# Graph convolution, linear attention and expert mixture over 6250 nodes

A Trainium2 kernel in raw Bass, and a series of changes to it. Each change is traced through the code, then its result is given.

The kernel is written per engine, and counting semaphores order everything across the sync, gpsimd, scalar, tensor and vector queues. Node tiles (49 of up to 128 rows) are normalised, transposed and stored to `xtd`, and a table `tbl` is gathered edge by edge in 98 windows of 16 columns, where the vector engine keeps running maxima in `stm` and running sums in `sts`. Sync stores each half window to the scratch arrays, while three passes of attention work are slotted between the window steps. Afterwards gpsimd gathers each node's result into `got`, and the expert layers run over twelve groups of four tiles and a last group of one. Most ring semaphores start at a nonzero count, so that `done(n)` and `free(n)` name the producer and the release of slot n.

## The inputs

The reference program's inputs, by name, type and shape:

~~~text
x: float32 [6250, 256]
src: int32 [200000]
dst: int32 [200000]
edge_weight1: float32 [200000, 1]
L0_gnn_W_bases: float32 [256, 128]
L0_gnn_W_comb: float32 [256, 96]
L0_gnn_b_comb: float32 [96]
L0_gnn_conv_bias: float32 [256]
L0_gnn_gn_weight: float32 [256]
L0_gnn_gn_bias: float32 [256]
L0_gnn_gn_mean_scale: float32 [256]
L0_mix_t: float32 [4]
L0_mix_w_qkv: float32 [256, 384]
L0_mix_mem_kv: float32 [2, 4, 32, 4]
L0_mix_w_out: float32 [128, 256]
L0_mix_b_out: float32 [256]
L0_mix_g_out: float32 [256]
L0_mix_g_pre: float32 [256]
L0_ffn_Wr: float32 [256, 8]
L0_ffn_br: float32 [8]
L0_ffn_W1: float32 [8, 256, 256]
L0_ffn_b1: float32 [8, 256]
L0_ffn_g1: float32 [8, 256]
L0_ffn_be1: float32 [8, 256]
L0_ffn_m1: float32 [8, 256]
L0_ffn_v1: float32 [8, 256]
L0_ffn_W2: float32 [8, 256, 256]
L0_ffn_b2: float32 [8, 256]
L0_ffn_g2: float32 [8, 256]
L0_ffn_be2: float32 [8, 256]
L0_ffn_m2: float32 [8, 256]
L0_ffn_v2: float32 [8, 256]
L0_ffn_Wo: float32 [8, 256, 256]
L0_ffn_bo: float32 [8, 256]
~~~

## The kernel

This version passes the check below. Parts that the changes do not touch are left out, as marked.

~~~python
from contextlib import ExitStack
import concourse.bass as bass
from concourse import mybir
F32 = mybir.dt.float32
I32 = mybir.dt.int32
ALU = mybir.AluOpType
ACT = mybir.ActivationFunctionType
AX = mybir.AxisListType
N = 6250
E = 200000
D = 256
P = 128
KD = D // P
NT = -(-N // P)
LAST = N - (NT - 1) * P
HEADS, BASES, AGGS = 8, 4, 3
F = D // HEADS
BF = BASES * F
KC = BASES * AGGS
CW = HEADS * KC
AH, AD, MEM = 4, 32, 4
HID = AH * AD
EX = 8
LN_EPS, GN_EPS, BN_EPS = 1e-5, 1e-5, 1e-3
BIG = 3.0e38
FAR = 1.0e9
U = 16
HW = U // 2
WIN = -(-E // (P * U))
T = WIN * U
RW = BF + 4
ST = AGGS * BF
FULL = E // T
REST = E - FULL * T
LB = 125
NB = E // LB
LP = 100
LC = NB // LP
PAIRS = NT // 2
PASS = PAIRS + 1
PLAIN = WIN - 3 * PASS
UNITS = 2 * PASS
GT = 4
GN = GT * P
GROUPS = NT // GT
ROUNDS = EX + 1
RING2 = 2
def done(n):
    return n + 1 + RING2
def free(n):
    return n + 1
class Chain:
    def __init__(self, eng, sem):
        self.eng, self.sem, self.base, self.n = eng, sem, 0, 0
    def __call__(self, ins):
        ins.then_inc(self.sem, 1)
        self.n += 1
        self.eng.wait_ge(self.sem, self.base + self.n)
    def mark(self, ins):
        ins.then_inc(self.sem, 1)
        self.n += 1
    def enter(self, i, per):
        self.start, self.per = self.base + self.n, per
        self.base, self.n = self.start + i * per, 0
    def leave(self, times):
        assert self.n == self.per, (self.n, self.per)
        self.base, self.n = self.start + times * self.per, 0
def bcast(ap, shape):
    return ap.broadcast_to(shape)
def program(nc, a, y, scratch):
    ctx = ExitStack()
    with ctx:
        def sb(name, shape, dt=F32):
            return ctx.enter_context(nc.sbuf_tensor(name, shape, dt))
        def sem(name):
            return ctx.enter_context(nc.semaphore(name))
        X = sb("X", [P, NT * D])
# ... lines 78 to 81 left out
        OH = -(-NT * LB // 64) * 64
# ... lines 83 to 89 left out
        GS = 2 * RW
# ... lines 91 to 93 left out
        TB = sb("TB", [P, NT * RW])
        TB3 = TB[:, :].rearrange("p (i f) -> p i f", f=RW)
        CB = sb("CB", [P, NT * CW])
        bn_x = CB[:, 0:NT * 6].rearrange("p (i f) -> p i f", f=6)
        CB3 = CB[:, :].rearrange("p (i f) -> p i f", f=CW)
        AUX = sb("AUX", [P, 3 * EX * KD * D])
# ... lines 100 to 134 left out
        GR = 7
# ... lines 136 to 138 left out
        EW = [AUX[:, n * EX * KD * D:(n + 1) * EX * KD * D].rearrange("p (e k n) -> p e k n", e=EX, k=KD)
# ... lines 140 to 189 left out
        bank = [ctx.enter_context(nc.psum_tensor(f"bank{n}", [P, 512], F32)) for n in range(8)]
# ... lines 191 to 196 left out
        def row_of(v):
            return v.partition_broadcast(P)
        s_pad = sem("s_pad"); s_lk = sem("s_lk")
        XCH = 4
# ... lines 201 to 230 left out
        CONST = 7
        block = ctx.enter_context(nc.Block())
        @block.sync
        def _(sp):
            with nc.allow_non_contiguous_dma(reason="one edge of each block"):
                sp.dma_start(lk[:, :], dst1.rearrange("(p c j) -> p c j", c=LC, j=LB)[:, :, LB - 1]).then_inc(s_lk, 16)
            tiles = (NT - 1) // XCH
            for n in range(XCH):
                sp.dma_start(X3[:, n * tiles:(n + 1) * tiles, :],
                             x_in[n * tiles * P:(n + 1) * tiles * P, :].rearrange("(i p) d -> p i d", p=P)).then_inc(s_x[n], 16)
            sp.wait_ge(s_pad, 5)
            sp.dma_start(X3[0:LAST, NT - 1, :], x_in[(NT - 1) * P:N, :]).then_inc(s_x[XCH], 16)
            even = FULL // 16 * 16
            for n, (v, at) in enumerate(((dst1, dst_all[:, 1:T + 1]), (src1, idx_all[:, 0:T]))):
                sp.dma_start(at[0:even, :], v[0:even * T].rearrange("(p t) -> p t", t=T)).then_inc(s_runs, 16)
                sp.dma_start(at[even:FULL, :], v[even * T:FULL * T].rearrange("(p t) -> p t", t=T)).then_inc(s_runs, 16)
                sp.dma_start(at[FULL:FULL + 1, 0:REST], v[FULL * T:E].rearrange("(p t) -> p t", p=1)).then_inc(s_runs, 16)
# ... lines 248 to 250 left out
            with sp.Fori(0, PAIRS) as i:
                for h in range(2):
                    sp.wait_ge(s_xt, done(i * 2 + h))
                    sp.dma_start(xtd[bass.ds((i * 2 + h) * P, P), :], xt[:, h, :, :].rearrange("p k n -> p (k n)")).then_inc(s_xst[h], 16)
            sp.wait_ge(s_xt, done(NT - 1))
            sp.dma_start(xtd[(NT - 1) * P:NT * P, :], xt[:, 0, :, :].rearrange("p k n -> p (k n)")).then_inc(s_xst[0], 16)
            sp.wait_ge(s_eTs, 1)
            sp.dma_start(e_d[1:NT * P + 1, :].rearrange("(i p) a -> i (p a)", p=P), endsT[:, :]).then_inc(s_ed, 16)
# ... lines 259 to 264 left out
            def window(w):
                for h in range(2):
                    sp.wait_ge(s_max, w * U + (h + 1) * HW + U)
                    sp.wait_ge(s_sum, w * U + (h + 1) * HW + U)
                    for to, ring_, c in ((W_run[0], stm, BF), (W_run[1], sts, 2 * BF)):
                        sp.dma_start(to[:, bass.ds(w * (U * c) + h * HW * c, HW * c)],
                                     ring_[:, h * HW:(h + 1) * HW, :].rearrange("p a b -> p (a b)")).then_inc(s_out[h], 16)
            def load_tile(n, ti, h):
                sp.wait_ge(s_pu, free(n))
                sp.dma_start(xl[:, h, :, :].rearrange("p k n -> p (k n)"), xtd[bass.ds(ti * P, P), :]).then_inc(s_xl[h], 16)
            sp.wait_ge(s_xst[0], 16 * PASS)
            sp.wait_ge(s_xst[1], 16 * PAIRS)
            for ps in range(3):
                with sp.Fori(0, PAIRS) as i:
                    for h in range(2):
                        load_tile(i * 2 + (ps * UNITS + h), i * 2 + h, h)
                    window(i + ps * PASS)
                load_tile(ps * UNITS + NT - 1, NT - 1, 0)
                window(ps * PASS + PAIRS)
            with sp.Fori(3 * PASS, WIN) as w:
                window(w)
# ... lines 286 to 289 left out
            def store(g, b, first, n=GT):
                sp.wait_ge(s_acc, (g + 1) * (ROUNDS * GT) + GT)
                if n == GT:
                    sp.dma_start(y[bass.ds(g * GN, GN), :].rearrange("(s p) d -> p s d", p=P), acc[:, b, :, :]).then_inc(s_y[b], 16)
                else:
                    sp.dma_start(y[(NT - 1) * P:N, :], acc[0:LAST, b, 0, :]).then_inc(s_y[b], 16)
            with sp.Fori(0, GROUPS // 2 - 1) as i:
                store(i * 2, 0, None)
                store(i * 2 + 1, 1, None)
            store(GROUPS - 2, 0, None)
            store(GROUPS - 1, 1, None)
            store(GROUPS, 0, None, 1)
            sp.wait_ge(s_y[0], 16 * (GROUPS // 2 + 1))
            sp.wait_ge(s_y[1], 16 * (GROUPS // 2))
        @block.gpsimd
        def _(pool):
            pool.iota(iota[:, :], pattern=[[1, P]], base=0, channel_multiplier=0).then_inc(s_con, 1)
            pool.iota(node[:, :], pattern=[[P, NT]], base=0, channel_multiplier=1).then_inc(s_con, 1)
            pool.memset(ident[:, :], 0.0).then_inc(s_mask, 1)
            pool.memset(ones[:, :], 1.0).then_inc(s_con, 1)
            pool.wait_ge(s_con, 3)
            pool.wait_ge(s_mask, 1)
            pool.affine_select(out=upto[:, :], in_=ones[:, :], compare_op=ALU.is_ge, fill=0.0, base=0,
                               pattern=[[1, P]], channel_multiplier=-1).then_inc(s_con, 1)
            pool.affine_select(out=ident[:, :], in_=ident[:, :], compare_op=ALU.not_equal, fill=1.0, base=0,
                               pattern=[[-1, P]], channel_multiplier=1).then_inc(s_con, 1)
            pool.affine_select(out=ones_last[:, :], in_=ones[:, :], compare_op=ALU.is_ge, fill=0.0, base=LAST - 1,
                               pattern=[[0, P]], channel_multiplier=-1).then_inc(s_con, 1)
            pool.memset(TB3[:, :, BF + 1:RW], 0.0).then_inc(s_con, 1)
            for n, name in enumerate(("L0_gnn_conv_bias", "L0_gnn_gn_weight", "L0_gnn_gn_bias", "L0_gnn_gn_mean_scale")):
                pool.dma_start(rows[:, n, :], row_of(a[name])).then_inc(s_wide, 16)
            pool.dma_start(b_comb[:, :], row_of(a["L0_gnn_b_comb"])).then_inc(s_wide, 16)
            pool.dma_start(b_r[:, :], row_of(a["L0_ffn_br"])).then_inc(s_wide, 16)
            pool.wait_ge(s_bidx, 1)
            for i in range(NT):
                pool.indirect_dma_start(out=blk[:, i, :], out_offset=None, in_=dst_blocks,
                                        in_offset=bass.IndirectOffsetOnAxis(ap=bidx[:, i:i + 1], axis=0)).then_inc(s_blk, 16)
            pool.wait_ge(s_ed, 32)
            pool.wait_ge(s_nix, 1)
            pool.indirect_dma_start(out=col[:, 3:4], out_offset=None, in_=e_d[:, :],
                                    in_offset=bass.IndirectOffsetOnAxis(ap=nidx[:, 0:1], axis=0)).then_inc(s_en, 16)
            pool.wait_ge(s_tbl, 16)
            pool.dma_start(b_out, row_of(a["L0_mix_b_out"])).then_inc(s_wide, 16)
            pool.dma_start(g_out, row_of(a["L0_mix_g_out"])).then_inc(s_wide, 16)
            with pool.Fori(0, WIN) as w:
                for u in range(U):
                    if u % HW == 0:
                        pool.wait_ge(s_iw, w * 2 + u // HW + 1)
                    if u % 4 == 0:
                        pool.wait_ge(s_max, w * U + u + 4)
                        pool.wait_ge(s_sum, w * U + u + 4)
                        pool.sem_inc(s_seen, 1)
                    pool.indirect_dma_start(out=ring[:, u, 0:RW], out_offset=None, in_=tbl[:, :],
                                            in_offset=bass.IndirectOffsetOnAxis(ap=iw[:, u:u + 1], axis=0)).then_inc(s_g[u], 16)
            pool.wait_ge(s_iw, 2 * WIN + 2)
            pool.wait_ge(s_out[0], 32 * WIN)
            pool.wait_ge(s_out[1], 32 * WIN)
            pool.wait_ge(s_fz, 1)
            at = bass.IndirectOffsetOnAxis(ap=fidx[:, 0:1], axis=0)
            parts = ((Wd[0], 0, BF), (Wd[1], BF, ST))
            for wd, c0, c1 in parts:
                pool.indirect_dma_start(out=fix[:, c0:c1], out_offset=None, in_=wd[:, :], in_offset=at,
                                        bounds_check=E - 1, oob_is_err=False).then_inc(s_fixg, 16)
            pool.wait_ge(s_fix, 3)
            for wd, c0, c1 in parts:
                pool.indirect_dma_start(out=wd[:, :], out_offset=at, in_=fix[:, c0:c1], in_offset=None,
                                        bounds_check=E - 1, oob_is_err=False).then_inc(s_fixs, 16)
            pool.wait_ge(s_fixs, 32)
            for i in range(NT):
                if i >= GR:
                    pool.wait_ge(s_pr, done(i - GR))
                for wd, c0, c1 in parts:
                    pool.indirect_dma_start(out=got[:, i % GR, c0:c1], out_offset=None, in_=wd[:, :],
                                            in_offset=bass.IndirectOffsetOnAxis(ap=pos[:, i:i + 1], axis=0)).then_inc(s_gf[i % GR], 16)
        @block.scalar
        def _(act):
            act.dma_start(wb[:, :, :], a["L0_gnn_W_bases"].rearrange("(k p) n -> p k n", p=P)).then_inc(s_w, 16)
            act.dma_start(wc[:, :, 0:CW], a["L0_gnn_W_comb"].rearrange("(k p) n -> p k n", p=P)).then_inc(s_w, 16)
            wq = a["L0_mix_w_qkv"].rearrange("(k p) n -> p k n", p=P)
            act.dma_start(wc[:, :, CW:CW + 2 * HID], wq[:, :, HID:3 * HID]).then_inc(s_w, 16)
            act.dma_start(wc[:, :, CW + 2 * HID:CW + 3 * HID], wq[:, :, 0:HID]).then_inc(s_w, 16)
            act.dma_start(wo[:, :], a["L0_mix_w_out"]).then_inc(s_w, 16)
            act.dma_start(wr[:, :, :], a["L0_ffn_Wr"].rearrange("(k p) n -> p k n", p=P)).then_inc(s_w, 16)
# ... lines 373 to 386 left out
            act.activation(tb_, ta, ACT.Sqrt).then_inc(s_q2, 1)
            act.wait_ge(s_q1, 2)
            act.activation(tb_, ta, ACT.Sqrt).then_inc(s_q2, 1)
            def tile_a(n, i, h):
                act.wait_ge(s_tr, done(n))
                act.wait_ge(s_bs, free(n))
                act.wait_ge(s_xst[h], i * 16)
                act.activation(xt[:, h, :, :].rearrange("p k n -> p (k n)"), bank[5 * h][:, 0:D], ACT.Copy).then_inc(s_xt, 1)
            def tile_b(n, h):
                act.wait_ge(s_bs, done(n))
                act.activation(TB3[:, bass.ds(n, 1), 0:BF].rearrange("p a f -> p (a f)"), bank[1 + h][:, 0:BF], ACT.Copy).then_inc(s_tb, 1)
            with act.Fori(0, PAIRS) as i:
                for h in range(2):
                    tile_a(i * 2 + h, i, h)
                for h in range(2):
                    tile_b(i * 2 + h, h)
            tile_a(NT - 1, PAIRS, 0)
            tile_b(NT - 1, 0)
            act.wait_ge(s_q1, 3)
            act.activation(tb_, ta, ACT.Sqrt).then_inc(s_q2, 1)
            act.wait_ge(s_runs, 16 * 7)
            act.wait_ge(s_pad, 5)
            for h in range(2):
                act.copy(iw[:, h * HW:(h + 1) * HW], idx_all[:, h * HW:(h + 1) * HW]).then_inc(s_iw, 1)
            act.wait_ge(s_bnv, 1)
            act.activation(bnt[:, :, :].rearrange("p a b -> p (a b)"), bns[:, :, :].rearrange("p a b -> p (a b)"), ACT.Sqrt).then_inc(s_bnq, 1)
            def window(w, hook):
                for u in range(U):
                    act.wait_ge(s_g[u], w * 16 + 16)
                    act.activation(ring[:, u, RW:RW + BF], ring[:, u, 0:BF], ACT.Copy, scale=ring[:, u, BF:BF + 1]).then_inc(s_prod, 1)
                    if u % HW == HW - 1:
                        h = u // HW
                        act.copy(iw[:, h * HW:(h + 1) * HW], idx_all[:, bass.ds(w * U + U + h * HW, HW)]).then_inc(s_iw, 1)
                    if hook:
                        hook(u)
            def pass_c(n, h, s, last=False):
                R = LAST if last else P
                if s == 1:
                    act.wait_ge(s_pu, done(n + UNITS))
                    act.wait_ge(s_cx, free(n))
                    act.activation(vs[0:R, h, 0:HID], bank[5 + h][0:R, 0:HID], ACT.Copy, scale=rn[0:R, bass.ds(n, 1)])
                if s == 3:
                    act.wait_ge(s_kt, done(n))
                    act.activation(ek[0:R, h, :], kt[0:R, h, :], ACT.Exp).then_inc(s_ek, 2 if last else 1)
            def pass_d(n, h, s, last=False):
                inc = 2 if last else 1
                if s == 1:
                    act.wait_ge(s_qd, done(n))
                    act.wait_ge(s_qn, free(n))
                    act.activation(eq[:, h, :], qd[:, h, :], ACT.Exp, scale=rn[:, bass.ds(n, 1)]).then_inc(s_eq, inc)
                if s == 4:
                    act.wait_ge(s_qT, done(n))
                    act.wait_ge(s_mx, free(n))
                    act.activation(qT[:, h, :], bank[4 * h][:, 0:P], ACT.Copy).then_inc(s_qTc, inc)
                if s == 6:
                    act.wait_ge(s_mo, done(n))
                    act.activation(xs[:, h, :], mo[:, h, :], ACT.Square,
                                   accum_out=cf[:, h, 0:1]).then_inc(s_act, 1)
                    act.wait_ge(s_act, n + 1)
                    act.activation(cf[:, h, 1:2], cf[:, h, 0:1], ACT.Sqrt).then_inc(s_nr, inc)
            with act.Fori(0, PASS) as w:
                window(w, None)
            act.wait_ge(s_em, 1)
            act.activation(mkm[:, 0:MEM], mk[:, 0, :], ACT.Exp, bias=col[:, 8:9]).then_inc(s_em, 1)
            act.wait_ge(s_emT, 1)
            act.activation(mT[:, 0:2 * P], bank[6][0:MEM, 0:2 * P], ACT.Copy).then_inc(s_emc, 1)
            with act.Fori(0, PAIRS) as i:
                window(i + PASS, lambda u: pass_c(i * 2 + u // HW, u // HW, u % HW))
            window(PASS + PAIRS, lambda u: pass_c(NT - 1, 0, u, True) if u < HW else None)
            act.wait_ge(s_cT, 1)
            act.activation(diag[:, :], bank[7][:, 256:384], ACT.Copy).then_inc(s_cTc, 1)
            act.wait_ge(s_m2, 1)
            act.activation(m2[:, :], bank[7][:, 0:D], ACT.Copy).then_inc(s_m2c, 1)
            with act.Fori(0, PAIRS) as i:
                window(i + 2 * PASS, lambda u: pass_d(i * 2 + u // HW, u // HW, u % HW))
# ... lines 462 to 464 left out
            def h_out(n, b):
                act.wait_ge(s_ph, done(n))
                act.activation(H3[:, bass.ds(n, 1), :].rearrange("p a f -> p (a f)"), bank[1 + b][:, 0:D], ACT.Copy).then_inc(s_h, 1)
            with act.Fori(0, PAIRS) as i:
                for b in range(2):
                    h_out(i * 2 + b, b)
            h_out(NT - 1, 0)
            def square(n, b):
                act.wait_ge(s_hc, n + 1)
                act.wait_ge(s_vr, free(n))
                act.activation(sq[:, b, :], H3[:, bass.ds(n, 1), :].rearrange("p a f -> p (a f)"), ACT.Square).then_inc(s_sq, 1)
# ... lines 476 to 480 left out
            act.activation(gnt[:, :], gnc[:, :], ACT.Sqrt).then_inc(s_gr, 1)
            def front_sqrt(n, b):
                act.wait_ge(s_f1, done(n))
                act.activation(cf[:, b, 2:3], cf[:, b, 1:2], ACT.Sqrt).then_inc(s_f2, 1)
            def front_out(n, b, gb, s):
                act.wait_ge(s_f4, done(n))
                act.activation(xg[:, gb, :, s * P:(s + 1) * P], bank[6][:, 0:D].rearrange("p (k n) -> p k n", k=KD),
                               ACT.Copy).then_inc(s_f5, 1)
            def evac(l, g, e, gb, w):
                src, sL, hb, sh, sN = ((0, s_L1, h1, s_h1, s_L2), (2, s_L2, h2, s_h2, s_L3))[l]
                q2 = g * (2 * EX) + 2 * e
                for m in range(KD):
                    act.wait_ge(sL, q2 + m + 5)
                    if m == 0 and l == 0:
                        act.wait_ge(s_L2, q2 + 2)
                    if m == 0 and l == 1:
                        act.wait_ge(s_L3, g * (ROUNDS * GT) + e * GT + (GT if e >= 2 else 0))
                    act.activation(hb[:, e % 2, m, 0:w], bank[src + m][:, 0:w], ACT.Relu,
                                   bias=bnb[:, l, e * KD + m:e * KD + m + 1], scale=bns[:, l, e * KD + m:e * KD + m + 1]).then_inc(sh, 1)
            def group(g, gb, w, nxt, n_next):
                ng = w // P
                evac(0, g, 0, gb, w)
                for e in range(EX):
                    if e == 0:
                        act.wait_ge(s_lm, g + 1)
                        act.activation(lg[:, 0:ng, :], lg[:, 0:ng, :], ACT.Exp).then_inc(s_le, 1)
                    if e == 1:
                        act.wait_ge(s_wT, g + 1)
                        act.activation(wT[:, 0:w], bank[7][0:EX, 0:w], ACT.Copy).then_inc(s_wTc, 1)
                    if e + 1 < EX:
                        evac(0, g, e + 1, gb, w)
                    evac(1, g, e, gb, w)
                    if 3 <= e < 3 + n_next:
                        front_out(nxt * GT + e - 3, (e - 3) % 2, 1 - gb, e - 3)
                    if e < n_next:
                        front_sqrt(nxt * GT + e, e % 2)
            for s in range(GT):
                front_sqrt(s, s % 2)
                front_out(s, s % 2, 0, s)
            with act.Fori(0, GROUPS // 2 - 1) as i:
                group(i * 2, 0, GN, i * 2 + 1, GT)
                group(i * 2 + 1, 1, GN, i * 2 + 2, GT)
            group(GROUPS - 2, 0, GN, GROUPS - 1, GT)
            group(GROUPS - 1, 1, GN, GROUPS, 1)
            group(GROUPS, 0, P, None, 0)
        @block.tensor
        def _(pe):
            for s in (s_tr, s_bs, s_pu, s_cx, s_qT, s_mx, s_ph, s_vr, s_f4):
                pe.sem_inc(s, RING2)
            pe.sem_inc(s_L1, 4)
            pe.sem_inc(s_L2, 4)
            pe.sem_inc(s_L3, 2 * GT)
            pe.wait_ge(s_con, CONST)
            pe.wait_ge(s_oh, 2)
            for c in range(LC):
                mm = pe.matmul(bank[3][:, 0:NT], oh_lo[:, c, :], oh_hi[:, c, :], start=(c == 0), stop=(c == LC - 1))
            mm.then_inc(s_hist, 1)
            pe.wait_ge(s_hists, 1)
# ... lines 539 to 541 left out
            def turn(n, h):
                pe.wait_ge(s_xs, done(n))
                pe.wait_ge(s_xt, free(n))
                for k in range(KD):
                    mm = pe.transpose(bank[5 * h][:, k * P:(k + 1) * P], xs[:, h, k * P:(k + 1) * P], ident[:, :])
                mm.then_inc(s_tr, 1)
            def base(n, h):
                pe.wait_ge(s_xt, done(n))
                pe.wait_ge(s_tb, free(n))
                for k in range(KD):
                    mm = pe.matmul(bank[1 + h][:, 0:BF], xt[:, h, k, :], wb[:, k, :], start=(k == 0), stop=(k == KD - 1))
                mm.then_inc(s_bs, 1)
# ... lines 554 to 568 left out
            pe.matmul(bank[0][:, 0:P], ones[:, :], diag[:, :], start=True, stop=True).then_inc(s_Bw, 1)
            def unit(ps, i, h, parts, inc=1):
                pe.wait_ge(s_xl[h], i * 16 + 16 * (ps * (PAIRS if h else PASS) + 1))
                for to, c0, c1 in parts:
                    for k in range(KD):
                        mm = pe.matmul(bank[to + h][:, 0:c1 - c0], xl[:, h, k, :], wc[:, k, c0:c1], start=(k == 0), stop=(k == KD - 1))
                mm.then_inc(s_pu, inc)
            pe.wait_ge(s_tb, done(NT - 1))
            pe.wait_ge(s_mask, 3)
# ... lines 578 to 588 left out
            pe.transpose(bank[6][0:MEM, 0:P], mkm[:, 0:MEM], ident[:, :])
            pe.transpose(bank[6][0:MEM, P:2 * P], mk[:, 1, :], ident[:, :]).then_inc(s_emT, 1)
            pe.wait_ge(s_emc, 1)
            pe.wait_ge(s_mem, 1)
            pe.matmul(bank[3][:, 0:HID + 1], mT[:, 0:P], mT[:, P:2 * P + 1], start=True, stop=False)
            def ctx_mm(n, h, last=False):
                R = LAST if last else P
                pe.wait_ge(s_ek, done(n))
                pe.matmul(bank[3][:, 0:HID + 1], ek[0:R, h, :], vs[0:R, h, :], start=False, stop=last).then_inc(s_cx, 2 if last else 1)
            def kv(n, i, h, inc=1):
                pe.wait_ge(s_kt, free(n))
                pe.wait_ge(s_ek, free(n))
                unit(1, i, h, ((1, CW, CW + HID), (5, CW + HID, CW + 2 * HID)), inc)
# ... lines 602 to 613 left out
            pe.wait_ge(s_m2c, 1)
            def q_mm(n, i, h, inc=1):
                pe.wait_ge(s_qd, free(n))
                unit(2, i, h, ((1, CW + 2 * HID, CW + 3 * HID),), inc)
            def mix(n, h, inc=1):
                pe.wait_ge(s_qn, done(n))
                pe.wait_ge(s_qTc, free(n))
                pe.transpose(bank[4 * h][:, 0:P], qn[:, h, :], ident[:, :]).then_inc(s_qT, inc)
                pe.wait_ge(s_qTc, done(n))
                pe.wait_ge(s_mo, free(n))
                pe.matmul(bank[5 + h][:, 0:D], qT[:, h, :], m2[:, :], start=True, stop=True).then_inc(s_mx, inc)
            pe.wait_ge(s_kt, done(NT))
            pe.wait_ge(s_ek, done(NT))
# ... lines 627 to 632 left out
            mix(NT - 1, 0, 2)
            pe.wait_ge(s_max, WIN * U + U)
            pe.wait_ge(s_sum, WIN * U + U)
            for n in range(AGGS):
                mm = pe.transpose(bank[4][:, n * P:(n + 1) * P], stm[:, U - 1, :] if n == 0 else sts[:, U - 1, (n - 1) * BF:n * BF], ident[:, :])
# ... lines 638 to 644 left out
            def add_up(n, b):
                pe.wait_ge(s_pr, done(n))
                pe.wait_ge(s_h, free(n))
                for k in range(KC):
                    mm = pe.matmul(bank[1 + b][:, 0:D], ident[:, :], prod[:, b, k, :], start=(k == 0), stop=(k == KC - 1))
                mm.then_inc(s_ph, 1)
            def sum_nodes(n, start=False, stop=False):
                pe.wait_ge(s_h, done(n))
                return pe.matmul(bank[3][:, 0:D], ones[:, :], H3[:, bass.ds(n, 1), :].rearrange("p a f -> p (a f)"), start=start, stop=stop)
# ... lines 654 to 664 left out
            def sum_squares(n, b, w, start=False, stop=False):
                pe.wait_ge(s_sq, done(n))
                pe.matmul(bank[4][:, 0:D], w, sq[:, b, :], start=start, stop=stop).then_inc(s_vr, 1)
# ... lines 668 to 673 left out
            def front_turn(n, b):
                pe.wait_ge(s_f3, done(n))
                pe.wait_ge(s_f5, done(n - 1))
                for k in range(KD):
                    mm = pe.transpose(bank[6][:, k * P:(k + 1) * P], xf[:, b, k * P:(k + 1) * P], ident[:, :])
                mm.then_inc(s_f4, 1)
            def layer(l, g, e, gb, w):
                q2 = g * (2 * EX) + 2 * e
                sL, sE = ((s_L1, s_h1), (s_L2, s_h2))[l]
                for m in range(KD):
                    pe.wait_ge(sE, q2 + m + 3)
                    if l == 1 and m == 0:
                        pe.wait_ge(s_h1, q2 + 2 + 4)
                    for k in range(KD):
                        rhs = xg[:, gb, k, 0:w] if l == 0 else h1[:, e % 2, k, 0:w]
                        mm = pe.matmul(bank[2 * l + m][:, 0:w], EW[l][:, e, k, m * P:(m + 1) * P], rhs, start=(k == 0), stop=(k == KD - 1))
                    mm.then_inc(sL, 1)
            def layer3(g, e, w):
                pe.wait_ge(s_h2, g * (2 * EX) + 2 * e + 2 + 4)
                ng = w // P
                for s in range(ng):
                    r = g * (ROUNDS * GT) + e * GT + s
                    if s % 2 == 0:
                        pe.wait_ge(s_acc, r + 2)
                    for k in range(KD):
                        mm = pe.matmul(bank[4 + s // 2][:, s % 2 * D:(s % 2 + 1) * D], h2[:, e % 2, k, s * P:(s + 1) * P],
                                       EW[2][:, e, k, :], start=(k == 0), stop=(k == KD - 1))
                    mm.then_inc(s_L3, 1 if ng == GT else GT)
            def router(g, gb, w):
                pe.wait_ge(s_wTc, g)
                for s in range(w // P):
                    for k in range(KD):
                        mm = pe.matmul(bank[7][:, s * EX:(s + 1) * EX], xg[:, gb, k, s * P:(s + 1) * P], wr[:, k, :],
                                       start=(k == 0), stop=(k == KD - 1))
                mm.then_inc(s_lg, 1)
            def weights_out(g, gb, w):
                pe.wait_ge(s_ws, g + 1)
                for s in range(w // P):
                    mm = pe.transpose(bank[7][0:EX, s * P:(s + 1) * P], wsm[:, gb, s, :], ident[:, :])
                mm.then_inc(s_wT, 1)
            def bias_round(g, w):
                pe.wait_ge(s_wTc, g + 1)
                ng = w // P
                for s in range(ng):
                    r = g * (ROUNDS * GT) + EX * GT + s
                    if s % 2 == 0:
                        pe.wait_ge(s_acc, r + 2)
                    pe.matmul(bank[4 + s // 2][:, s % 2 * D:(s % 2 + 1) * D], wT[:, s * P:(s + 1) * P], bo[:, :],
                              start=True, stop=True).then_inc(s_L3, 1 if ng == GT else GT)
            def group(g, gb, w, nxt, n_next):
                pe.wait_ge(s_f5, g * GT + w // P + RING2)
                layer(0, g, 0, gb, w)
                router(g, gb, w)
                for e in range(EX):
                    if e + 1 < EX:
                        layer(0, g, e + 1, gb, w)
                    if e == 0:
                        weights_out(g, gb, w)
                    layer(1, g, e, gb, w)
                    if 2 <= e < 2 + n_next:
                        front_turn(nxt * GT + e - 2, (e - 2) % 2)
                    if e > 0:
                        layer3(g, e - 1, w)
                layer3(g, EX - 1, w)
                bias_round(g, w)
# ... lines 739 to 745 left out
            group(GROUPS - 1, 1, GN, GROUPS, 1)
            group(GROUPS, 0, P, None, 0)
        @block.vector
        def _(v):
            ch = Chain(v, s_dve)
            for s in (s_xs, s_kb, s_kt, s_qd, s_qn, s_mo, s_pr, s_f1, s_f3):
                v.sem_inc(s, RING2)
            v.sem_inc(s_acc, GT)
            v.memset(idx_all[96:P, REST:T + U], 0).then_inc(s_pad, 1)
            v.memset(idx_all[0:96, T:T + U], 0).then_inc(s_pad, 1)
            v.memset(dst_all[96:P, REST + 1:T + 1], -1).then_inc(s_pad, 1)
            v.memset(dst_all[0:1, 0:1], -1).then_inc(s_pad, 1)
            v.memset(X3[96:P, NT - 1, :], 0.0).then_inc(s_pad, 1)
            def inv_root(y, val, t):
                ch(v.tensor_tensor(t, y, y, ALU.mult))
                ch(v.tensor_tensor(t, t, val, ALU.mult))
                ch(v.tensor_scalar(t, t, -0.5, 1.5, ALU.mult, ALU.add))
                ch(v.tensor_tensor(y, y, t, ALU.mult))
# ... lines 764 to 781 left out
            def stats(n):
                ch.mark(v.bn_stats(bn_x[:, bass.ds(n, 1), :].rearrange("p a f -> p (a f)"), X3[:, bass.ds(n, 1), :].rearrange("p a f -> p (a f)")))
# ... lines 784 to 807 left out
            def norm(n, h):
                v.wait_ge(s_tr, free(n))
                v.tensor_scalar(xs[:, h, :], X3[:, bass.ds(n, 1), :].rearrange("p a f -> p (a f)"), rstd[:, bass.ds(n, 1)], nmr[:, bass.ds(n, 1)],
                                ALU.mult, ALU.add).then_inc(s_xs, 1)
# ... lines 812 to 850 left out
            for k in range(KD):
                v.tensor_scalar(wc[:, k, CW:CW + 3 * HID], wc[:, k, CW:CW + 3 * HID], gpre[:, k:k + 1], None, ALU.mult).then_inc(s_mask, 1)
            v.wait_ge(s_bnT, 1)
            for l in range(2):
# ... lines 855 to 882 left out
            ch(v.memset(vs[:, :, HID:HID + 1], 1.0))
            ch(v.memset(mT[:, 2 * P:2 * P + 1], 1.0))
            v.memset(stm[:, U - 1, :], 0.0).then_inc(s_max, U)
            v.memset(sts[:, U - 1, :], 0.0).then_inc(s_sum, U)
            def window(w, hook):
                for u in range(U):
                    pv = (u - 1) % U
                    if u % HW == 0:
                        v.wait_ge(s_out[u // HW], w * 32)
                    v.wait_ge(s_prod, w * U + u + 1)
                    v.wait_ge(s_max, w * U + U + u)
                    v.scalar_tensor_tensor(out=stm[:, u, :], in0=stm[:, pv, :], scalar=neg[:, bass.ds(w * U + u, 1)],
                                           in1=ring[:, u, 0:BF], op0=ALU.add, op1=ALU.max).then_inc(s_max, 1)
                    v.wait_ge(s_sum, w * U + U + u)
                    v.scalar_tensor_tensor(out=sts[:, u, :].rearrange("p (a b) -> p a b", a=2),
                                           in0=sts[:, pv, :].rearrange("p (a b) -> p a b", a=2),
                                           scalar=con[:, bass.ds(w * U + u, 1)],
                                           in1=ring[:, u, :].rearrange("p (a b) -> p a b", a=2)[:, :, 0:BF],
                                           op0=ALU.mult, op1=ALU.add).then_inc(s_sum, 1)
                    if hook:
                        hook(u)
            def pass_b(n, h, s, last=False):
                R = LAST if last else P
                if s == 2:
                    v.wait_ge(s_pu, done(n))
                    ch(v.scalar_tensor_tensor(out=M[0:R, :], in0=bank[1 + h][0:R, CW:CW + HID], scalar=rn[0:R, bass.ds(n, 1)],
                                              in1=M[0:R, :], op0=ALU.mult, op1=ALU.max))
                if s == 4:
                    v.tensor_tensor(CB3[:, bass.ds(n, 1), :].rearrange("p a f -> p (a f)"), bank[1 + h][:, 0:CW], b_comb[:, :],
                                    ALU.add).then_inc(s_kb, 2 if last else 1)
            v.wait_ge(s_wide, 16 * 8)
            with v.Fori(0, PAIRS) as i:
# ... lines 915 to 932 left out
            def pass_c(n, h, s, last=False):
                R = LAST if last else P
                if s == 2:
                    v.wait_ge(s_pu, done(n + UNITS))
                    v.wait_ge(s_ek, free(n))
                    v.scalar_tensor_tensor(out=kt[0:R, h, :], in0=bank[1 + h][0:R, 0:HID], scalar=rn[0:R, bass.ds(n, 1)], in1=Mb[0:R, :],
                                           op0=ALU.mult, op1=ALU.subtract).then_inc(s_kt, 2 if last else 1)
            with v.Fori(0, PAIRS) as i:
                window(i + PASS, lambda u: pass_c(i * 2 + u // HW, u // HW, u % HW))
# ... lines 942 to 946 left out
            def pass_d(n, h, s, last=False):
# ... lines 948 to 950 left out
                if s == 0:
# ... lines 952 to 954 left out
                    v.tensor_tensor(qd[:, h, :].rearrange("p (h d) -> p h d", h=AH), q3, bcast(small[:, h, 0:AH].unsqueeze(2), b3),
                                    ALU.subtract).then_inc(s_qd, inc)
                if s == 3:
                    e3 = eq[:, h, :].rearrange("p (h d) -> p h d", h=AH)
# ... lines 959 to 962 left out
                    v.tensor_tensor(qn[:, h, :].rearrange("p (h d) -> p h d", h=AH), e3, bcast(small[:, h, 8:8 + AH].unsqueeze(2), b3),
                                    ALU.mult).then_inc(s_qn, inc)
                if s == 5:
                    v.wait_ge(s_mx, done(n))
                    v.tensor_tensor(mo[:, h, :], bank[5 + h][:, 0:D], b_out, ALU.add).then_inc(s_mo, inc)
                if s == 7:
                    x1 = X3[:, bass.ds(n, 1), :].rearrange("p a f -> p (a f)")
# ... lines 970 to 984 left out
            for n in range(AGGS):
                v.tensor_tensor_scan(carT[:, n, 1:P + 1], (runn if n == 0 else runw)[:, :], bank[4][:, n * P:(n + 1) * P], 0.0,
                                     ALU.add if n == 0 else ALU.mult, ALU.max if n == 0 else ALU.add).then_inc(s_car, 1)
            v.wait_ge(s_carT, 1)
            v.wait_ge(s_fixg, 32)
            for n in range(AGGS):
                v.tensor_tensor(fix[:, n * BF:(n + 1) * BF], fix[:, n * BF:(n + 1) * BF], bank[5][:, n * P:(n + 1) * P],
                                ALU.max if n == 0 else ALU.add).then_inc(s_fix, 1)
            def combine(n, j, b, i7):
                g = got[:, j, :]
# ... lines 995 to 1025 left out
            def center(n):
                h = H3[:, bass.ds(n, 1), :].rearrange("p a f -> p (a f)")
                v.tensor_tensor(h, h, gnc[:, :], ALU.add).then_inc(s_hc, 1)
# ... lines 1029 to 1040 left out
            def front1(n, b):
                h = H3[:, bass.ds(n, 1), :].rearrange("p a f -> p (a f)")
                x1 = X3[:, bass.ds(n, 1), :].rearrange("p a f -> p (a f)")
                ch(v.tensor_tensor(h, h, gnA[:, :], ALU.mult))
                ch(v.tensor_tensor(h, h, gn_b, ALU.add))
                ch(v.scalar_tensor_tensor(out=x1, in0=h, scalar=0.0, in1=x1, op0=ALU.max, op1=ALU.add))
                v.sem_inc(s_step, 1)
                ch(v.bn_stats(bn6[:, b, :], x1))
                v.sem_inc(s_step, 1)
                ch(v.bn_aggr(mv[:, b, :], bn6[:, b, :]))
                v.tensor_scalar(cf[:, b, 1:2], mv[:, b, 1:2], LN_EPS, None, ALU.add).then_inc(s_f1, 1)
            def front2(n, b):
                v.wait_ge(s_f2, done(n))
                ch(v.reciprocal(cf[:, b, 3:4], cf[:, b, 2:3]))
                inv_root(cf[:, b, 3:4], cf[:, b, 1:2], cf[:, b, 4:5])
                ch(v.scalar_tensor_tensor(out=cf[:, b, 5:6], in0=mv[:, b, 0:1], scalar=-1.0, in1=cf[:, b, 3:4], op0=ALU.mult, op1=ALU.mult))
                v.wait_ge(s_f4, free(n))
                v.tensor_scalar(xf[:, b, :], X3[:, bass.ds(n, 1), :].rearrange("p a f -> p (a f)"), cf[:, b, 3:4], cf[:, b, 5:6],
                                ALU.mult, ALU.add).then_inc(s_f3, 1)
            def softmax(g, gb, ng):
                b3 = [P, ng, EX]
                v.wait_ge(s_lg, g + 1)
                ch(v.tensor_tensor(lg[:, 0:ng, :], bank[7][:, 0:ng * EX].rearrange("p (s e) -> p s e", s=ng),
                                   bcast(b_r[:, :].unsqueeze(1), b3), ALU.add))
                ch(v.tensor_reduce(rsm[:, 0, 0:ng], lg[:, 0:ng, :], AX.X, ALU.max))
                v.tensor_tensor(lg[:, 0:ng, :], lg[:, 0:ng, :], bcast(rsm[:, 0, 0:ng].unsqueeze(2), b3), ALU.subtract).then_inc(s_lm, 1)
                v.wait_ge(s_le, g + 1)
                ch(v.tensor_reduce(rsm[:, 1, 0:ng], lg[:, 0:ng, :], AX.X, ALU.add))
                ch(v.reciprocal(rsm[:, 0, 0:ng], rsm[:, 1, 0:ng]))
                v.tensor_tensor(wsm[:, gb, 0:ng, :], lg[:, 0:ng, :], bcast(rsm[:, 0, 0:ng].unsqueeze(2), b3), ALU.mult).then_inc(s_ws, 1)
            def add_round(g, gb, e, ng):
                for s in range(ng):
                    r = g * (ROUNDS * GT) + e * GT + s
                    inc = 1 if ng == GT else GT
                    ps = bank[4 + s // 2][:, s % 2 * D:(s % 2 + 1) * D]
                    v.wait_ge(s_L3, r + inc + 2 * GT + (1 if ng == GT and s % 2 == 0 else 0))
                    out = acc[:, gb, s, :]
                    v.wait_ge(s_acc, r + 1)
                    if e == 0:
                        x1 = X3[:, bass.ds(g * GT + s, 1), :].rearrange("p a f -> p (a f)")
                        v.scalar_tensor_tensor(out=out, in0=ps, scalar=wsm[:, gb, s, 0:1], in1=x1, op0=ALU.mult, op1=ALU.add).then_inc(s_acc, inc)
                    elif e < EX:
                        v.scalar_tensor_tensor(out=out, in0=ps, scalar=wsm[:, gb, s, e:e + 1], in1=out, op0=ALU.mult, op1=ALU.add).then_inc(s_acc, inc)
                    else:
                        v.tensor_tensor(out, out, ps, ALU.add).then_inc(s_acc, inc)
            def group(g, gb, w, nxt, n_next, prev_stores):
                ng = w // P
                softmax(g, gb, ng)
                for e in range(ROUNDS):
                    if e < n_next:
                        front1(nxt * GT + e, e % 2)
                    if e == 0:
                        v.wait_ge(s_ws, g + 1)
                        v.wait_ge(s_y[gb], prev_stores)
                    if 1 <= e < 1 + n_next:
                        front2(nxt * GT + e - 1, (e - 1) % 2)
                    add_round(g, gb, e, ng)
            for s in range(GT):
                front1(s, s % 2)
                front2(s, s % 2)
# ... lines 1101 to 1108 left out
_INS = ["x", "src", "dst", "L0_gnn_W_bases", "L0_gnn_W_comb", "L0_gnn_b_comb", "L0_gnn_conv_bias", "L0_gnn_gn_weight",
# ... lines 1110 to 1112 left out
def kernel(**inputs):
# ... lines 1114 to 1119 left out
    for name in _INS:
        arr = _np.ascontiguousarray(inputs[name])
        arrays[f"in_{name}"] = arr
        aps[name] = nc.dram_tensor(f"in_{name}", arr.shape, _mybir.dt.from_np(arr.dtype), kind="ExternalInput").ap()
    out = nc.dram_tensor("out_y", (N, D), F32, kind="ExternalOutput").ap()
    scratch = {
        "tbl": nc.dram_tensor("scratch_table", (NT * P, RW), F32, kind="Internal").ap(),
        "xtd": nc.dram_tensor("scratch_xt", (NT * P, D), F32, kind="Internal").ap(),
        "maxes": nc.dram_tensor("scratch_maxes", (P * T, BF), F32, kind="Internal").ap(),
        "sums": nc.dram_tensor("scratch_sums", (P * T, 2 * BF), F32, kind="Internal").ap(),
        "ends": nc.dram_tensor("scratch_ends", (NT * P + 1, 1), F32, kind="Internal").ap(),
# ... lines 1131 to 1135 left out
~~~

## The check

Each version is built for the chip and then run in the instruction-level simulator with its race detector on. The run must end, and the outputs must be finite and agree with the reference within bounds. A version can fail by a data race (a PSUM bank conflict among them), a semaphore race, a deadlock, NaN or inf, wrong values, a read of memory that it has not written, or a refusal by the build. The simulator fills memory that was never written with NaN and refuses most reads of bytes that still belong to an earlier tile.

## Change 1, to the kernel above

~~~diff
--- before.py
+++ after.py
@@ -238,7 +238,7 @@
             for n in range(XCH):
                 sp.dma_start(X3[:, n * tiles:(n + 1) * tiles, :],
                              x_in[n * tiles * P:(n + 1) * tiles * P, :].rearrange("(i p) d -> p i d", p=P)).then_inc(s_x[n], 16)
-            sp.wait_ge(s_pad, 5)
+            sp.wait_ge(s_pad, 4)
             sp.dma_start(X3[0:LAST, NT - 1, :], x_in[(NT - 1) * P:N, :]).then_inc(s_x[XCH], 16)
             even = FULL // 16 * 16
             for n, (v, at) in enumerate(((dst1, dst_all[:, 1:T + 1]), (src1, idx_all[:, 0:T]))):
@@ -405,7 +405,7 @@
             act.wait_ge(s_q1, 3)
             act.activation(tb_, ta, ACT.Sqrt).then_inc(s_q2, 1)
             act.wait_ge(s_runs, 16 * 7)
-            act.wait_ge(s_pad, 5)
+            act.wait_ge(s_pad, 4)
             for h in range(2):
                 act.copy(iw[:, h * HW:(h + 1) * HW], idx_all[:, h * HW:(h + 1) * HW]).then_inc(s_iw, 1)
             act.wait_ge(s_bnv, 1)
@@ -510,10 +510,10 @@
                     if e + 1 < EX:
                         evac(0, g, e + 1, gb, w)
                     evac(1, g, e, gb, w)
+                    if e < n_next:
+                        front_sqrt(nxt * GT + e, e % 2)
                     if 3 <= e < 3 + n_next:
                         front_out(nxt * GT + e - 3, (e - 3) % 2, 1 - gb, e - 3)
-                    if e < n_next:
-                        front_sqrt(nxt * GT + e, e % 2)
             for s in range(GT):
                 front_sqrt(s, s % 2)
                 front_out(s, s % 2, 0, s)
@@ -752,7 +752,6 @@
                 v.sem_inc(s, RING2)
             v.sem_inc(s_acc, GT)
             v.memset(idx_all[96:P, REST:T + U], 0).then_inc(s_pad, 1)
-            v.memset(idx_all[0:96, T:T + U], 0).then_inc(s_pad, 1)
             v.memset(dst_all[96:P, REST + 1:T + 1], -1).then_inc(s_pad, 1)
             v.memset(dst_all[0:1, 0:1], -1).then_inc(s_pad, 1)
             v.memset(X3[96:P, NT - 1, :], 0.0).then_inc(s_pad, 1)
~~~

The change removes the memset of `idx_all[0:96, T:T + U]`, lowers both `s_pad` waits to 4, and moves `front_sqrt` ahead of `front_out` in the scalar engine's `group`. Two things are to be checked: whether every column of `idx_all` that `window` copies into `iw` has been written, and whether the `s_f1` count that `front_sqrt` waits for can be reached without the `front_out` that follows it.

The loads fill columns 0 to 1567 of `idx_all` on partitions 0 to 126, and 0 to 863 on partition 127. The remaining `idx_all` memset covers partitions 96 to 127 from column 864. Window w copies eight columns from `w * U + U + h * HW`; at w = 97, h = 0 these are 1568 to 1575. On partitions 0 to 95 the removed memset was their writer, so `act.copy` reads unwritten bytes. Window 97's gathers use indices copied in window 96 and the gather loop ends there, so this read alone would not harm a chip.

At e = 3 of group 0, `front_sqrt(7)` wants `s_f1` at 10 and has 9 until `front1(7)`. That follows `add_round` of e = 2, which wants `s_L3` at 18 and has 16. `layer3` of e = 2 stands behind `front_turn(5)`, which waits for `front_out(4)`, now behind `front_sqrt(7)`. This circle is a second fault, met later because every window precedes the groups on the scalar queue.

Verdict: it reads memory that it has not written, or goes out of bounds.

Result: the version read memory that it had not written, or went out of bounds.

~~~text
RuntimeError: Attempt to read data for sbuf tensor AUX (id: 10) accessed memory that's partially uninitialized
~~~

## Change 2, to the kernel above

~~~diff
--- before.py
+++ after.py
@@ -44,6 +44,7 @@
 GN = GT * P
 GROUPS = NT // GT
 ROUNDS = EX + 1
+L3_START = 3 * GT
 RING2 = 2
 def done(n):
     return n + 1 + RING2
@@ -272,8 +273,8 @@
             def load_tile(n, ti, h):
                 sp.wait_ge(s_pu, free(n))
                 sp.dma_start(xl[:, h, :, :].rearrange("p k n -> p (k n)"), xtd[bass.ds(ti * P, P), :]).then_inc(s_xl[h], 16)
-            sp.wait_ge(s_xst[0], 16 * PASS)
-            sp.wait_ge(s_xst[1], 16 * PAIRS)
+            sp.wait_ge(s_xst[0], 16 * PASS + 16)
+            sp.wait_ge(s_xst[1], 16 * PAIRS + 16)
             for ps in range(3):
                 with sp.Fori(0, PAIRS) as i:
                     for h in range(2):
@@ -299,8 +300,8 @@
             store(GROUPS - 2, 0, None)
             store(GROUPS - 1, 1, None)
             store(GROUPS, 0, None, 1)
-            sp.wait_ge(s_y[0], 16 * (GROUPS // 2 + 1))
-            sp.wait_ge(s_y[1], 16 * (GROUPS // 2))
+            sp.wait_ge(s_y[0], 16 * (GROUPS // 2 + 1) + 16)
+            sp.wait_ge(s_y[1], 16 * (GROUPS // 2) + 16)
         @block.gpsimd
         def _(pool):
             pool.iota(iota[:, :], pattern=[[1, P]], base=0, channel_multiplier=0).then_inc(s_con, 1)
@@ -342,8 +343,8 @@
                     pool.indirect_dma_start(out=ring[:, u, 0:RW], out_offset=None, in_=tbl[:, :],
                                             in_offset=bass.IndirectOffsetOnAxis(ap=iw[:, u:u + 1], axis=0)).then_inc(s_g[u], 16)
             pool.wait_ge(s_iw, 2 * WIN + 2)
-            pool.wait_ge(s_out[0], 32 * WIN)
-            pool.wait_ge(s_out[1], 32 * WIN)
+            pool.wait_ge(s_out[0], 32 * WIN + 32)
+            pool.wait_ge(s_out[1], 32 * WIN + 32)
             pool.wait_ge(s_fz, 1)
             at = bass.IndirectOffsetOnAxis(ap=fidx[:, 0:1], axis=0)
             parts = ((Wd[0], 0, BF), (Wd[1], BF, ST))
@@ -390,7 +391,7 @@
             def tile_a(n, i, h):
                 act.wait_ge(s_tr, done(n))
                 act.wait_ge(s_bs, free(n))
-                act.wait_ge(s_xst[h], i * 16)
+                act.wait_ge(s_xst[h], i * 16 + 16)
                 act.activation(xt[:, h, :, :].rearrange("p k n -> p (k n)"), bank[5 * h][:, 0:D], ACT.Copy).then_inc(s_xt, 1)
             def tile_b(n, h):
                 act.wait_ge(s_bs, done(n))
@@ -494,7 +495,7 @@
                     if m == 0 and l == 0:
                         act.wait_ge(s_L2, q2 + 2)
                     if m == 0 and l == 1:
-                        act.wait_ge(s_L3, g * (ROUNDS * GT) + e * GT + (GT if e >= 2 else 0))
+                        act.wait_ge(s_L3, g * (ROUNDS * GT) + e * GT + (GT if e >= 2 else 0) + L3_START - 2 * GT)
                     act.activation(hb[:, e % 2, m, 0:w], bank[src + m][:, 0:w], ACT.Relu,
                                    bias=bnb[:, l, e * KD + m:e * KD + m + 1], scale=bns[:, l, e * KD + m:e * KD + m + 1]).then_inc(sh, 1)
             def group(g, gb, w, nxt, n_next):
@@ -528,8 +529,9 @@
             for s in (s_tr, s_bs, s_pu, s_cx, s_qT, s_mx, s_ph, s_vr, s_f4):
                 pe.sem_inc(s, RING2)
             pe.sem_inc(s_L1, 4)
+            pe.sem_inc(s_wTc, 1)
             pe.sem_inc(s_L2, 4)
-            pe.sem_inc(s_L3, 2 * GT)
+            pe.sem_inc(s_L3, L3_START)
             pe.wait_ge(s_con, CONST)
             pe.wait_ge(s_oh, 2)
             for c in range(LC):
@@ -700,7 +702,7 @@
                                        EW[2][:, e, k, :], start=(k == 0), stop=(k == KD - 1))
                     mm.then_inc(s_L3, 1 if ng == GT else GT)
             def router(g, gb, w):
-                pe.wait_ge(s_wTc, g)
+                pe.wait_ge(s_wTc, g + 1)
                 for s in range(w // P):
                     for k in range(KD):
                         mm = pe.matmul(bank[7][:, s * EX:(s + 1) * EX], xg[:, gb, k, s * P:(s + 1) * P], wr[:, k, :],
@@ -712,7 +714,7 @@
                     mm = pe.transpose(bank[7][0:EX, s * P:(s + 1) * P], wsm[:, gb, s, :], ident[:, :])
                 mm.then_inc(s_wT, 1)
             def bias_round(g, w):
-                pe.wait_ge(s_wTc, g + 1)
+                pe.wait_ge(s_wTc, g + 2)
                 ng = w // P
                 for s in range(ng):
                     r = g * (ROUNDS * GT) + EX * GT + s
@@ -751,6 +753,10 @@
             for s in (s_xs, s_kb, s_kt, s_qd, s_qn, s_mo, s_pr, s_f1, s_f3):
                 v.sem_inc(s, RING2)
             v.sem_inc(s_acc, GT)
+            for h in range(2):
+                v.sem_inc(s_out[h], 32)
+                v.sem_inc(s_y[h], 16)
+                v.sem_inc(s_xst[h], 16)
             v.memset(idx_all[96:P, REST:T + U], 0).then_inc(s_pad, 1)
             v.memset(idx_all[0:96, T:T + U], 0).then_inc(s_pad, 1)
             v.memset(dst_all[96:P, REST + 1:T + 1], -1).then_inc(s_pad, 1)
@@ -888,7 +894,7 @@
                 for u in range(U):
                     pv = (u - 1) % U
                     if u % HW == 0:
-                        v.wait_ge(s_out[u // HW], w * 32)
+                        v.wait_ge(s_out[u // HW], w * 32 + 32)
                     v.wait_ge(s_prod, w * U + u + 1)
                     v.wait_ge(s_max, w * U + U + u)
                     v.scalar_tensor_tensor(out=stm[:, u, :], in0=stm[:, pv, :], scalar=neg[:, bass.ds(w * U + u, 1)],
@@ -1073,7 +1079,7 @@
                     r = g * (ROUNDS * GT) + e * GT + s
                     inc = 1 if ng == GT else GT
                     ps = bank[4 + s // 2][:, s % 2 * D:(s % 2 + 1) * D]
-                    v.wait_ge(s_L3, r + inc + 2 * GT + (1 if ng == GT and s % 2 == 0 else 0))
+                    v.wait_ge(s_L3, r + inc + L3_START + (1 if ng == GT and s % 2 == 0 else 0))
                     out = acc[:, gb, s, :]
                     v.wait_ge(s_acc, r + 1)
                     if e == 0:
@@ -1091,7 +1097,7 @@
                         front1(nxt * GT + e, e % 2)
                     if e == 0:
                         v.wait_ge(s_ws, g + 1)
-                        v.wait_ge(s_y[gb], prev_stores)
+                        v.wait_ge(s_y[gb], prev_stores + 16)
                     if 1 <= e < 1 + n_next:
                         front2(nxt * GT + e - 1, (e - 1) % 2)
                     add_round(g, gb, e, ng)
~~~

The change gives `s_out`, `s_y`, `s_xst` and `s_wTc` nonzero starting counts, starts `s_L3` at `L3_START`, and raises waits on these semaphores. Two things are to be checked: whether every wait on `s_out`, `s_y`, `s_xst` and `s_wTc` rises by exactly what its semaphore's start adds, and whether the `s_L3` waits in `evac` and `add_round` still name the same matmuls.

`v.sem_inc` puts 32 on each `s_out` and 16 on each `s_y` and `s_xst`; the tensor engine puts 1 on `s_wTc`. A window adds 32 to each `s_out`: `window` asks `w * 32 + 32`, the stores of w windows, and gpsimd asks 3168, those of 98. `tile_a` asks `i * 16 + 16`, i stores from `xt[:, h]`; sync asks 416 and 400, for 25 and 24 stores. The final `s_y` waits are 128 and 112, for seven and six stores, and `group` adds 16 to `prev_stores`. `router` asks `g + 1` for g copies of `wT`, `bias_round` `g + 2` for g + 1.

`s_L3` starts at 12 where it was 8. `evac` adds `L3_START - 2 * GT` = 4: at e = 2 of group 0 it asks 16, four increments above the start, the matmuls of e = 0 that read the same `h2` slot. `add_round` at r = 0 asks 14, two increments, both halves of `bank[4]`. Those are the distances that 12 and 10 had from 8.

Verdict: it passes the check.

Result: the version passed the check.

## Change 3, to the kernel above

~~~diff
--- before.py
+++ after.py
@@ -405,7 +405,7 @@
             act.wait_ge(s_q1, 3)
             act.activation(tb_, ta, ACT.Sqrt).then_inc(s_q2, 1)
             act.wait_ge(s_runs, 16 * 7)
-            act.wait_ge(s_pad, 5)
+            act.wait_ge(s_pad, 4)
             for h in range(2):
                 act.copy(iw[:, h * HW:(h + 1) * HW], idx_all[:, h * HW:(h + 1) * HW]).then_inc(s_iw, 1)
             act.wait_ge(s_bnv, 1)
~~~

The change lowers the scalar engine's `s_pad` wait, ahead of the first copies from `idx_all` into `iw`, from 5 to 4. Two things are to be checked: whether both memsets of `idx_all` are complete before those copies read it, and whether no later scalar-engine instruction relies on this wait for the memset of `X3[96:P, NT - 1, :]`.

The vector engine issues the two `idx_all` memsets first and second, the two `dst_all` memsets next, and the `X3` memset fifth; each raises `s_pad` by 1 on completion. The page "PSUM — Partial Sum Buffer" of the Trainium skill states that this engine's queue is strict FIFO, so a count of 4 includes both `idx_all` memsets. The loads into `idx_all` are covered by `act.wait_ge(s_runs, 16 * 7)`, one line above, and sync issues those loads behind its own `sp.wait_ge(s_pad, 5)`.

The fifth memset is already in the scalar engine's past. Before this line it ran `tile_a(NT - 1, PAIRS, 0)`, which waits for `s_tr` at `done(48)` = 51. `turn` raises `s_tr` after waiting for `s_xs` at `done(n)`, and `norm` raises `s_xs` on the vector engine, where the memsets stand first in program order. The 49th `norm` therefore follows all five memsets, and its result had reached `xt` through the transposes. The `X3` memset is complete whether the line asks 4 or 5.

Verdict: it passes the check.

Result: the version passed the check.

## Change 4, on top of change 2

~~~diff
--- before.py
+++ after.py
@@ -1079,7 +1079,7 @@
                     r = g * (ROUNDS * GT) + e * GT + s
                     inc = 1 if ng == GT else GT
                     ps = bank[4 + s // 2][:, s % 2 * D:(s % 2 + 1) * D]
-                    v.wait_ge(s_L3, r + inc + L3_START + (1 if ng == GT and s % 2 == 0 else 0))
+                    v.wait_ge(s_L3, r + inc + 2 * GT + (1 if ng == GT and s % 2 == 0 else 0))
                     out = acc[:, gb, s, :]
                     v.wait_ge(s_acc, r + 1)
                     if e == 0:
@@ -1097,7 +1097,7 @@
                         front1(nxt * GT + e, e % 2)
                     if e == 0:
                         v.wait_ge(s_ws, g + 1)
-                        v.wait_ge(s_y[gb], prev_stores + 16)
+                        v.wait_ge(s_y[gb], prev_stores)
                     if 1 <= e < 1 + n_next:
                         front2(nxt * GT + e - 1, (e - 1) % 2)
                     add_round(g, gb, e, ng)
~~~

The change makes `add_round` wait on `s_L3` with offset `2 * GT` in place of `L3_START`, and makes the vector engine's `group` wait on `s_y[gb]` for `prev_stores` without the added 16. Two things are to be checked: whether the matmuls into `ps` are complete before `add_round` reads it, and whether the earlier store from `acc[:, gb]` is complete before `acc` is overwritten.

`s_L3` starts at `L3_START` = 12, and `layer3` adds 1 per tile slot in a group of four. In group 0, e = 0, `add_round` asks 0 + 1 + 8 + 1 = 10 for s = 0, 1 + 1 + 8 = 10 for s = 1, and 12 for s = 2 and s = 3. The start alone meets all four, so no matmul is required. `layer3` of e = 0 stands behind `weights_out`, which needs the `s_ws` that the vector engine has just raised.

At s = 0 the vector engine reads `bank[4][:, 0:256]`, where `sum_squares` left its totals. At s = 1 it reads columns 256 to 511. The transposes of `stm` and `sts` filled `bank[4]` up to column 383; the first printed writer of columns 384 to 511 is `layer3`. That read takes partly unwritten PSUM.

`s_y[gb]` starts at 16, so the wait for `prev_stores` passes with one store of `acc[:, gb]` still outstanding. This second fault needs a slot's second use, since a first use has no earlier store, so the read in group 0 comes first.

Verdict: it reads memory that it has not written, or goes out of bounds.

Result: the version read memory that it had not written, or went out of bounds.

~~~text
RuntimeError: Attempt to read data for psum tensor bank4 (id: 5) accessed memory that's partially uninitialized
~~~
